# A change to a kernel

A Trainium2 kernel in raw Bass. Each change is traced through the code before it is run; then its result is given, and at the end why.

## The inputs

From the reference program:

~~~python
kernel_name = 'mk_audio_tower_d1_tok_audfeat2048_r4_aa2db9'
~~~

The reference program's inputs, by name, type and shape:

~~~text
x: float32 [64, 750, 1]
L0_tok_W: float32 [512, 128]
L0_tok_b: float32 [512]
L0_attn_Wq: float32 [512, 512]
L0_attn_Wk: float32 [512, 512]
L0_attn_Wv: float32 [512, 512]
L0_attn_Wo: float32 [512, 512]
L0_ffn_w_gate_up: float32 [4096, 512]
L0_ffn_w_down: float32 [512, 2048]
~~~

## The kernel

This version passes the check below. Parts that the changes do not touch are left out, as marked.

~~~python
from contextlib import ExitStack
import concourse.bass as bass
from concourse import mybir
F32 = mybir.dt.float32
F32R = mybir.dt.float32r
ALU = mybir.AluOpType
ACT = mybir.ActivationFunctionType
AX_X = mybir.AxisListType.X
P = 128
B, SEQ = 64, 750
PATCH, STRIDE = 128, 64
NPOS = len(range(0, SEQ - PATCH + 1, STRIDE))
TOK = NPOS * B
NT = TOK // P
D, H, HD = 512, 16, 32
KT = D // P
NG, GB, NQ = 2, 32, 4
HQ = H // NQ
DH = HQ * HD
INTER = 2048
NB = INTER // P
FW = 2 * KT * P + D
BR = 32
# ... lines 24 to 32 left out
PARTS = [(0, 4), (4, 8), (8, 10)]
ROTATE = [("k", 0, 0), ("k", 0, 1), ("q", 0, 0), ("q", 0, 1), ("k", 0, 2), ("q", 0, 2)]
PROJECT = ROTATE + [(x, g, n) for x, g in (("v", 0), ("k", 1), ("q", 1), ("v", 1)) for n in range(len(PARTS))]
DRAIN = [item for item in PROJECT if item not in ROTATE]
CHUNKS = [(0, 7), (7, 9)]
TURN = [(x, n) for n in range(len(PARTS)) for x in "kq"]
NORMS = [(0, t) for t in range(NT)] + [(1, t) for t in (1, 0, 2, 4, 3)]
LN2 = {t: n for n, (ln, t) in enumerate(NORMS) if ln == 1}
WHOLE = 2
UNITS = [(0, 1, (0, 4), (7, 6, 5, 4)), (0, 0, (0, 4), (3, 2, 1, 0)), (0, 2, (0, 2), (9, 8)),
         (1, 2, (2, 4), (9, 8)), (1, 4, (0, 4), (7, 6, 5, 4)), (1, 3, (0, 4), (3, 2, 1, 0))]
VALUES = [(unit[0], i) for unit in UNITS for i in unit[3]]
WO = [1, 0, 2, 4, 3]
POOL_SCORES = [(1, 5), (1, 7)]
POOL_VALUES = [(0, 9), (0, 8), (1, 8), (1, 7), (1, 4)]
SOFTMAX = [(0, 0, (0, 7)), (0, 0, (7, 10)), (0, 1, (4, 10)), (0, 1, (0, 4)),
# ... lines 49 to 56 stand in the diff
A, Z = 0, 1
FIRST, TILES = (0, 2), (2, 3)
GATE = (((5, 0), (6, 0)), ((5, 0), (7, 0)))
UP = (((5, 2 * P), (6, 2 * P)), ((6, 0), (0, 0)))
DOWN = ((0, 1), (2, 3, 4))
# ... lines 62 to 68 stand in the diff
def part_of(i):
    return next(n for n, (a, b) in enumerate(PARTS) if a <= i < b)
def columns(unit):
    _, t, (a, b), _ = UNITS[unit]
    return slice(P * t + GB * a, P * t + GB * b)
def audio_tower(nc, patches, w_tok, w_dims, b_tok, w_k, w_q, w_v, w_o, w_ffn, consts, out):
    ctx = ExitStack()
    with ctx:
        def sb(name, shape, dt=F32, stack=ctx):
            return stack.enter_context(nc.sbuf_tensor(name, shape, dt))
        def sem(name):
            return ctx.enter_context(nc.semaphore(name))
        def f32(ap):
            return ap.bitcast(F32)
        ps = ctx.enter_context(nc.psum_tensor("ps", [P, 8, 512], F32))
# ... lines 84 to 89 left out
        wo = sb("wo", [P, KT, D])
        whole_mem = ExitStack()
        whole = sb("whole", [P, 2, KT, TOK], F32, whole_mem)
        whole_mem.close()
        attn, xf = whole[:, 0], whole[:, 1, :, 0:2 * P]
        xT = sb("xT", [P, 2, KT, TOK], F32R)
        gu = sb("gu", [P, 2, 3 * P])
        h = sb("h", [P, NT, D])
        xn = sb("xn", [P, 2, D])
        stats = sb("stats", [P, NT, 6])
        mv = sb("mv", [P, NT, 2])
        var, half = sb("var", [P, NT, 1]), sb("half", [P, NT, 1])
        neghalf = sb("neghalf", [P, 1])
        warm = sb("warm", [P, 1])
        rs0, rs1, rstd = (sb(n, [P, NT, 1]) for n in ("rs0", "rs1", "rstd"))
        early_mem = ExitStack()
        pat = sb("pat", [P, TOK], F32, early_mem)
        wtok = sb("wtok", [P, D], F32, early_mem)
        dims = sb("dims", [P, KT, P + BR], F32, early_mem)
        centred = sb("centred", [P, KT, P + BR], F32, early_mem)
        average = sb("average", [P, P], F32, early_mem)
        fold = sb("fold", [P, 3, D], F32, early_mem)
        fold_hi, fold_bias = (sb(n, [P, 3, DH], F32R, early_mem) for n in ("fold_hi", "fold_bias"))
        fold_part = sb("fold_part", [P, 3, DH], F32, early_mem)
        quarter, pick = (sb(n, [P, P], F32R, early_mem) for n in ("quarter", "pick"))
        spread = sb("spread", [P, 3, DH], F32R, early_mem)
        sums = sb("sums", [P, 2, P], F32, early_mem)
        bias_raw = sb("bias_raw", [2 * BR, D], F32, early_mem)
        bias_hi, bias = (sb(n, [2 * BR, D], F32R, early_mem) for n in ("bias_hi", "bias"))
        share_raw = sb("share_raw", [2 * BR, P], F32, early_mem)
        share = sb("share", [2 * BR, P], F32R, early_mem)
        early_mem.close()
        wgu = sb("wgu", [P, 2, 2, 2 * KT * P], F32R)
        wd = sb("wd", [P, 2, 2, D], F32R)
        hT = sb("hT", [P, 2, 2, 3 * P], F32R)
        ob = sb("ob", [P, 3, D])
        silu = sb("silu", [P, 2, 3 * P])
        apart = sb("apart", [P, NT, NQ])
# ... lines 128 to 140 stand in the diff
        share_set, average_set, quarter_set, neghalf_set = (sem(n) for n in ("share_set", "average_set", "quarter_set", "neghalf_set"))
        bias_high, bias_low = sem("bias_high"), sem("bias_low")
        pick_set, sums_set, dma_spread = sem("pick_set"), sem("sums_set"), [sem(f"dma_spread{n}") for n in range(3)]
        mean_mm, centred_set = sem("mean_mm"), sem("centred_set")
        tok_mm, h_sb, ln_mv, ln_var, ln_pow, xn_ready = (sem(n) for n in ("tok_mm", "h_sb", "ln_mv", "ln_var", "ln_pow", "xn_ready"))
        apart_set, scale_mm, scale_sb = sem("apart_set"), sem("scale_mm"), sem("scale_sb")
        fold_mm, fold_sb, fold_bias_mm, fold_bias_hi, fold_bias_read, fold_bias_set = (
            sem(n) for n in ("fold_mm", "fold_sb", "fold_bias_mm", "fold_bias_hi", "fold_bias_read", "fold_bias_set"))
# ... lines 149 to 160 stand in the diff
        dma_down = [sem(f"dma_down{n}") for n in range(SLOTS)]
        minus_set, low_sum = sem("minus_set"), [sem(f"low_sum{n}") for n in range(3)]
        dve_step, xf_sb, xs_hi, xs_lo = (sem(n) for n in ("dve_step", "xf_sb", "xs_hi", "xs_lo"))
# ... lines 164 to 166 left out
        def mm3(pe, dst, lhs, rhs, first, last):
            for n, (a, b) in enumerate(((0, 0), (0, 1), (1, 0))):
                ins = pe.matmul(dst, lhs[a], rhs[b], start=first and n == 0, stop=last and n == 2)
            return ins
# ... lines 171 to 200 left out
        def sums_landed(eng, i):
            eng.wait_ge(low_sum[i % 3], 16 * ((i - S1) // 3 + 1))
        def store(eng, t, q, buffer):
            g, i = QUADRANTS[t][q]
            eng.dma_start(out[GB * g:GB * (g + 1), i, :], ob[GB * q:GB * (q + 1), buffer, :]).then_inc(dma_out, 16)
        block = ctx.enter_context(nc.Block())
        @block.sync
        def _(sp):
            sp.dma_start(pat[:, :], patches).then_inc(dma_pat, 16)
            sp.dma_start(wtok[:, :], w_tok).then_inc(dma_tok, 16)
            sp.dma_start(bias_raw[:, :], b_tok.broadcast_to([2 * BR, D])).then_inc(dma_bias, 16)
# ... lines 212 to 216 left out
            sp.dma_start(wo[:, :, :].rearrange("p k n -> p (k n)"), w_o).then_inc(dma_wo, 16)
# ... lines 218 to 227 left out
            def next_gate_up(i):
# ... lines 229 to 232 left out
                else:
                    sp.wait_ge(wgu_lo, i - S2 + 1)
# ... lines 235 to 243 left out
            for x in range(3):
                sp.wait_ge(fold_bias_mm, x + 1)
# ... lines 246 to 266 left out
            sp.wait_ge(dma_out, 16 * NQ * NT)
        @block.gpsimd
        def _(pool):
            def low(dst, src, hi, done):
                pool.tensor_tensor(dst, src, f32(hi), ALU.subtract).then_inc(done, 1)
# ... lines 272 to 275 left out
            def key_add(n):
# ... lines 277 to 279 left out
                pool.tensor_tensor(k_all[:, 0, a:b].rearrange("p i n -> p (i n)"), by_cos[:, m % 2, 0:DH * (b - a)],
                                   by_sin[:, m % 2, 0:DH * (b - a)], ALU.add).then_inc(key_sum, 1)
            def scores(g, i):
# ... lines 283 to 288 left out
            def spread_bias(x):
                pool.wait_ge(fold_bias_set, x + 1)
                for n in range(len(PARTS)):
                    pool.dma_start(spread[GB * n:GB * n + 2 * NQ, x], fold_bias[0:P:GB // 2, x]).then_inc(dma_spread[x], 16)
# ... lines 293 to 298 stand in the diff
            pool.memset(neghalf[:, :], -0.5).then_inc(neghalf_set, 1)
            pool.wait_ge(neghalf_set, 1)
# ... lines 301 to 306 left out
            key_add(2)
            spread_bias(1)
# ... lines 309 to 315 stand in the diff
            values(0, 8)
            low_weights(4)
            low_weights(5)
            scores(1, 5)
            low_weights(6)
            scores(1, 7)
            for i in range(7, S2):
                low_weights(i)
# ... lines 324 to 329 stand in the diff
            with pool.Fori(0, NB // SLOTS) as n:
                for u in range(SLOTS):
                    lo_down(SLOTS * n + u, u % 2, u)
        @block.scalar
        def _(act):
            def split_hi(dst, src, done):
                act.activation(dst, src, ACT.Copy).then_inc(done, 1)
            def embedded(t):
                act.wait_ge(tok_mm, t + 1)
                act.activation(h[:, t], ps[:, EMBED_BANK[t], :], ACT.Copy).then_inc(h_sb, 1)
            def folded(x):
                act.wait_ge(fold_mm, x + 1)
                act.activation(fold[:, x], ps[:, FOLD_BANK, :], ACT.Copy).then_inc(fold_sb, 1)
            def folded_bias(x):
                act.wait_ge(fold_bias_mm, x + 1)
                bank = ps[:, BIAS_BANK, 0:DH]
                split_hi(fold_hi[:, x], bank, fold_bias_hi)
                act.activation(fold_part[:, x], bank, ACT.Copy, scale=cut["low"]).then_inc(fold_bias_read, 1)
            def chunk_out(n):
# ... lines 349 to 352 left out
                act.activation(sums[0:rows, n], ps[0:rows, CHUNK_BANK[n], 0:P], ACT.Copy).then_inc(chunk_sb, 1)
# ... lines 354 to 360 left out
            def drain(item):
                x, g, n = item
                a, b = PARTS[n]
                at = PROJECT.index(item)
                act.wait_ge(project_mm, at + 1)
                src = ps[:, PROJECT_BANK[at], :]
                if x == "v":
                    act.wait_ge(scale_sb, g + 1)
                    for i in range(a, b):
                        last = act.activation(v_all[:, g, i], src[:, DH * (i - a):DH * (i - a + 1)], ACT.Copy, scale=scale[:, g, i:i + 1])
                else:
                    dst = {"k": k_all, "q": q_all}[x]
                    last = act.activation(dst[:, g, a:b].rearrange("p i n -> p (i n)"), src[:, 0:DH * (b - a)], ACT.Copy)
                last.then_inc(drained, 1)
            def hi_xT(n):
                t = NORMS[n][1]
                act.wait_ge(xnT_mm, n + 1 - NT)
                split_hi(xT[:, 0, :, P * t:P * (t + 1)],
                         ps[:, LN2_BANK[t], :].rearrange("p (k n) -> p k n", k=KT), xT_hi)
            def exponential(n):
                part = slice(*SOFTMAX[n][2])
                act.wait_ge(exp_in, n + 1)
                act.activation(pr[:, part], pr[:, part], ACT.Exp).then_inc(exp_out, 1)
# ... lines 384 to 391 stand in the diff
            def hi_gu(i, ring, slot):
                act.wait_ge(dma_stage[slot], stage_count(Z, i, slot))
                split_hi(wgu[:, ring, 0], stage[:, slot, 0:2 * KT * P], wgu_hi)
            def hi_whole():
                act.wait_ge(xf_sb, 2)
# ... lines 397 to 403 stand in the diff
            def hi_weights(i):
                slot = i % SLOTS
                act.wait_ge(dma_stage[slot], stage_count(A, i, slot))
                act.wait_ge(gu_mm[A], 2 * (i - 2 if i < S0 else i - 1))
                split_hi(gate_up_parts(i)[:, 0], stage[:, slot, 0:2 * KT * P], wgu_hi)
# ... lines 409 to 411 left out
            def hi_down(i, ring, slot):
                split_hi(wd[:, ring, 0], stage[:, slot, 2 * KT * P:FW], wd_hi)
            act.wait_ge(dma_bias, 16)
            split_hi(bias_hi[:, :], bias_raw[:, :], bias_high)
# ... lines 416 to 418 left out
            split_hi(quarter[:, :], cut["quarter"], quarter_set)
            split_hi(pick[:, :], cut["pick"], pick_set)
            folded(0)
# ... lines 422 to 436 stand in the diff
            exponential(2)
            exponential(3)
            for item in DRAIN[3:9]:
# ... lines 440 to 452 stand in the diff
                act.activation(silu[:, ring, 0:P * TILES[p]], ps[:, gate, at:at + P * TILES[p]], ACT.Silu).then_inc(silu_done[p], 1)
            def first_pass(i):
                silu_gate(A, i, i % 2)
                if i >= S0:
                    act.wait_ge(gu_prod[A], i + 1)
                    split_hi(hT[:, i % 2, 0, 0:2 * P], gu[:, i % 2, 0:2 * P], hT_hi)
            def second_pass(i, u, first=False, next_gu=True, next_down=True):
# ... lines 460 to 468 left out
                split_hi(hT[:, ring, 0], gu[:, ring], hT_hi)
                if next_down:
                    if not (isinstance(i, int) and i < 1):
                        act.wait_ge(down_mm[Z], i)
                        act.wait_ge(wd_lo, i + NS)
# ... lines 474 to 481 stand in the diff
            first_pass(3)
            minus_weights(6)
            hi_attn(2)
            for i in range(4, 8):
                first_pass(i)
                minus_weights(i + 3)
# ... lines 488 to 490 left out
            first_pass(9)
            hi_weights(12)
# ... lines 493 to 499 stand in the diff
            first_pass(13)
            hi_weights(15)
# ... lines 502 to 528 left out
        def _(dve):
            steps = [0]
            def step(ins):
                steps[0] += 1
                ins.then_inc(dve_step, 1)
                dve.wait_ge(dve_step, steps[0])
            def statistics(n):
# ... lines 536 to 538 left out
                else:
                    dve.wait_ge(wo_mm, WO.index(t) + 1)
# ... lines 541 to 544 left out
                dve.tensor_scalar(var[:, t], mv[:, t, 1:2], EPS, None, ALU.add).then_inc(ln_var, 1)
# ... lines 546 to 552 left out
            def normalise(n):
# ... lines 554 to 557 left out
                dve.tensor_scalar(xn[:, m % 2], h[:, t], mv[:, t, 0:1], rstd[:, t],
                                  ALU.subtract, ALU.mult).then_inc(xn_ready, 1)
# ... lines 560 to 562 left out
            def low(n):
                t = NORMS[n][1]
                cols = slice(P * t, P * (t + 1))
                dve.wait_ge(xT_hi, n + 1 - NT - WHOLE)
                dve.tensor_tensor(xT[:, 1, :, cols], ps[:, LN2_BANK[t], :].rearrange("p (k n) -> p k n", k=KT),
                                  f32(xT[:, 0, :, cols]), ALU.subtract).then_inc(xT_lo, 1)
            def bias_join(x):
                dve.wait_ge(fold_bias_hi, x + 1)
                dve.wait_ge(fold_bias_read, x + 1)
                dve.scalar_tensor_tensor(fold_bias[:, x], f32(fold_hi[:, x]), cut["sign"], fold_part[:, x], ALU.mult, ALU.add)\
                   .then_inc(fold_bias_set, 1)
            def tables(g):
                dve.wait_ge(scale_mm, g + 1)
                dve.tensor_copy(scale[:, g], ps[:, SCALE_BANK[g], 0:NPOS]).then_inc(scale_sb, 1)
                dve.wait_ge(scale_sb, g + 1)
                for table, angle in ((tcos, "cos"), (tsin, "sin")):
                    last = dve.tensor_tensor(table[:, g], cut[angle].rearrange("p (i d) -> p i d", d=HD),
                                             repeated(scale[:, g], 2, HD), ALU.mult)
                step(last)
            def rotation(src, g, part, buffer):
# ... lines 583 to 588 left out
                for n in range(2):
                    last = dve.tensor_tensor(halves[0][:, :, :, n], halves[1][:, :, :, 1 - n],
                                             repeated(angle[:, :, n], 2, HQ), ALU.mult)
                return by, last
            def rotate(x, n):
                m, at = ROTATE.index((x, 0, n)), PROJECT.index((x, 0, n))
                a, b = PARTS[n]
                dve.wait_ge(project_mm, at + 1)
# ... lines 597 to 601 left out
                if x == "q":
                    dve.wait_ge(rot_read, m + 1)
                    dve.tensor_tensor(q_all[:, 0, a:b].rearrange("p i n -> p (i n)"), by[0], by[1], ALU.add).then_inc(query_sum, 1)
            def turn(x, n):
# ... lines 606 to 613 left out
                dve.tensor_tensor(raw, by[0], by[1], ALU.add).then_inc(turned, 1)
            def scores(g, i):
# ... lines 616 to 620 left out
                score_reduce(i).then_inc(score_sum, 1)
# ... lines 622 to 632 left out
            def softmax_in(n):
# ... lines 634 to 638 left out
                else:
                    dve.wait_ge(score_sum, part[1])
# ... lines 641 to 644 left out
                dve.scalar_tensor_tensor(rows(pr, part), rows(sm, part), -BIG, repeated(flat, 2, NPOS),
                                         ALU.max, ALU.subtract).then_inc(exp_in, 1)
            def softmax_out(n):
# ... lines 648 to 652 left out
                last = dve.tensor_tensor(rows(pr, part), rows(pr, part), repeated(inverse, 2, NPOS), ALU.mult)
# ... lines 654 to 679 left out
            dve.memset(average[:, :], 1 / D).then_inc(average_set, 1)
# ... lines 681 to 693 left out
            bias_join(0)
# ... lines 695 to 700 left out
            bias_join(1)
# ... lines 702 to 705 left out
            for i in range(4, 8):
                early_products(i)
            rotate("k", 2)
# ... lines 709 to 721 stand in the diff
            softmax_in(3)
            softmax_out(2)
            values(0, 7, 6, 5, 4)
# ... lines 725 to 736 left out
            def lo_gu(i, ring, slot):
                dve.wait_ge(wgu_hi, i + (NL + 1))
                dve.tensor_tensor(wgu[:, ring, 1], stage[:, slot, 0:2 * KT * P], f32(wgu[:, ring, 0]), ALU.subtract)\
                   .then_inc(wgu_lo, 1)
            def up_product(p, i, ring):
                cols = slice(0, P * TILES[p])
                (up, at) = UP[p][ring]
                if p == A and i >= 2:
                    dve.wait_ge(down_mm[A], i - 1)
                dve.wait_ge(gu_mm[p], 2 * i + 2)
# ... lines 747 to 752 stand in the diff
            def low_weights(i):
                dve.wait_ge(wgu_hi, i - S2 + 1)
                parts = gate_up_parts(i)
                dve.tensor_tensor(parts[:, 1], stage[:, i % SLOTS, 0:2 * KT * P], f32(parts[:, 0]), ALU.subtract).then_inc(wgu_lo, 1)
            def low_weights_down(i):
                slot, ring = i % SLOTS, i % 2
                dve.wait_ge(wd_hi, i - S0 + 1)
                dve.tensor_tensor(wd[:, ring, 1], stage[:, slot, 2 * KT * P:FW], f32(wd[:, ring, 0]), ALU.subtract).then_inc(wd_lo, 1)
            def low_units(i):
                dve.wait_ge(hT_hi, i - S0 + 1)
                dve.tensor_tensor(hT[:, i % 2, 1, 0:2 * P], gu[:, i % 2, 0:2 * P], f32(hT[:, i % 2, 0, 0:2 * P]), ALU.subtract)\
# ... lines 764 to 766 left out
            def second_pass(i, u, next_gu=True):
# ... lines 768 to 770 left out
                dve.tensor_tensor(hT[:, ring, 1], gu[:, ring], f32(hT[:, ring, 0]), ALU.subtract).then_inc(hT_lo, 1)
                if next_gu:
                    lo_gu(i + 2, ring, (u + 2) % SLOTS)
            def tile_sum(p, u):
                dve.wait_ge(down_mm[p], NB + u)
                if p == Z and u < TILES[A]:
                    dve.wait_ge(dma_out, 16 * NQ * TILES[A])
# ... lines 778 to 783 stand in the diff
            scores(1, 1)
# ... lines 785 to 791 stand in the diff
            scores(1, 5)
            first_pass(4)
# ... lines 794 to 799 stand in the diff
            scores(1, 8)
            first_pass(7)
            scores(1, 9)
# ... lines 803 to 806 left out
            low_weights(11)
            first_pass(9)
            softmax_in(5)
            low_weights(12)
            first_pass(10)
            softmax_out(5)
            low_weights(13)
# ... lines 814 to 818 left out
            first_pass(13)
            low_weights(14)
# ... lines 821 to 827 stand in the diff
            statistics(LN2[3])
            normalise(LN2[3])
# ... lines 830 to 850 left out
        def _(pe):
# ... lines 852 to 855 left out
            def embed_bias(t):
                pe.wait_ge(bias_low, 2)
                pe.matmul(ps[:, EMBED_BANK[t], :], share[:, :], bias[:, :], start=False, stop=True).then_inc(tok_mm, 1)
# ... lines 859 to 862 left out
            def read_out(stage, n):
                if stage == "embedding":
                    pe.wait_ge(h_sb, n + 1)
                if stage == "fold":
                    pe.wait_ge(fold_sb, n + 1)
                if stage == "fold bias":
                    pe.wait_ge(fold_bias_read, n + 1)
                if stage == "scale":
                    pe.wait_ge(scale_sb, n + 1)
                if stage == "projection":
                    if n in ROTATE:
                        pe.wait_ge(rot_read, ROTATE.index(n) + 1)
                    else:
                        pe.wait_ge(drained, DRAIN.index(n) + 1)
                if stage == "chunk":
                    pe.wait_ge(chunk_sb, n + 1)
                if stage == "scores":
# ... lines 880 to 885 stand in the diff
                    pe.wait_ge(xT_lo, n + 1 - NT - WHOLE)
            def average_dims():
                pe.wait_ge(dma_dims, 16)
                for k in range(KT):
                    ins = pe.matmul(ps[:, MEAN_BANK, 0:P + BR], average[:, :], dims[:, k], start=k == 0, stop=k == KT - 1)
                ins.then_inc(mean_mm, 1)
            def fold_weight(x):
                pe.wait_ge(dma_stage[x], 16)
# ... lines 894 to 906 stand in the diff
                bank = PROJECT_BANK[PROJECT.index(item)]
                if last:
                    read_out(*last)
                pe.wait_ge(fold_sb, x + 1)
                for i in range(a, b):
# ... lines 912 to 919 stand in the diff
                dst = ps[:, PROJECT_BANK[PROJECT.index(item)], 0:DH * (b - a)].rearrange("p (i n) -> p i n", n=DH)
                pe.wait_ge(quarter_set, 1)
                pe.wait_ge(fold_bias_set, x + 1)
                pe.matmul(dst, quarter[:, :], repeated(fold_bias[:, x], 1, b - a), start=False, stop=True).then_inc(project_mm, 1)
            def project(item, last=None):
                project_tokens(item, last)
                project_bias(item)
            def project_biases(x, g):
                m = "kqv".index(x)
                pe.wait_ge(pick_set, 1)
                pe.wait_ge(dma_spread[m], 16 * len(PARTS))
                for n, (a, b) in enumerate(PARTS):
                    rows = slice(GB * n, GB * n + 2 * NQ)
                    dst = ps[:, PROJECT_BANK[PROJECT.index((x, g, n))], 0:DH * (b - a)].rearrange("p (i n) -> p i n", n=DH)
                    pe.matmul(dst, pick[rows, :], repeated(spread[rows, m], 1, b - a), start=False, stop=True).then_inc(project_mm, 1)
            def project_parts(x, g, *last):
                for n in range(len(PARTS)):
                    project_tokens((x, g, n), last[n])
                project_biases(x, g)
            def score_sums(n, last):
                a, b = CHUNKS[n]
                rows = HQ * (b * (b + 1) - a * (a + 1)) // 2
                pairs = prod[:, a * (a + 1) // 2:b * (b + 1) // 2].rearrange("p j (h d) -> p (j h) d", d=HD)
                read_out(*last)
                pe.wait_ge(product_set, b)
                for d in range(HD):
                    ins = pe.matmul(ps[0:rows, CHUNK_BANK[n], 0:P], pairs[:, :, d], cut["ident"],
                                    is_transpose=True, start=d == 0, stop=d == HD - 1)
                ins.then_inc(chunk_mm, 1)
            def score_place(n, last):
                a, b = CHUNKS[n]
                rows = HQ * (b * (b + 1) - a * (a + 1)) // 2
                read_out(*last)
                pe.wait_ge(chunk_sb, n + 1)
                pe.matmul(ps[:, SCORE_BANK[n], 0:HQ * NPOS * (b - a)], sums[0:rows + 1, n],
                          cut["place"][0:rows + 1, HQ * NPOS * a:HQ * NPOS * b], start=True, stop=True).then_inc(place_mm, 1)
            def spread_scale(g):
                for at, cols in ((0, apart[:, 0:3]),) if g == 0 else ((0, apart[:, 3:5]), (8, apart[:, 2, 2:4])):
                    if len(cols.shape) == 3:
                        cols = cols.rearrange("p t q -> p (t q)")
                    ins = pe.matmul(ps[:, SCALE_BANK[g], at:at + cols.shape[1]], cut["batch"], cols, start=at == 0, stop=at == 8 or g == 0)
                ins.then_inc(scale_mm, 1)
            def transposes(n, last):
                m, t = n - NT, NORMS[n][1]
                pe.wait_ge(xn_ready, m + 1)
                read_out(*last)
                for k in range(KT):
                    ins = pe.transpose(ps[:, LN2_BANK[t], P * k:P * (k + 1)], xn[:, m % 2, P * k:P * (k + 1)], cut["ident"])
                ins.then_inc(xnT_mm, 1)
            def value_sums(u, last):
                g, t, (a, b), queries = UNITS[u]
                read_out(*last)
                for i in queries:
                    pe.wait_ge(pv_pool if (g, i) in POOL_VALUES else pv_dve, value_number((g, i)))
                    dst = ps[:, UNIT_BANK[u], :].rearrange("p (k q b) -> p k q b", k=KT, q=NQ)[:, :, QUADRANTS[t].index((g, i))]
                    for j in range(i + 1):
                        ins = pe.matmul(dst, products(i)[:, j], cut["ident"], start=j == 0, stop=j == i, is_transpose=True)
                    ins.then_inc(pv_mm, 1)
            def project_out(t, units, last):
# ... lines 979 to 987 stand in the diff
            pe.wait_ge(dma_pat, 16)
            pe.wait_ge(dma_tok, 16)
# ... lines 990 to 992 left out
            embed_tokens(2)
            for t in range(3):
# ... lines 995 to 1000 stand in the diff
            project_bias(("k", 0, 1))
            pe.wait_ge(apart_set, 3)
            read_out("embedding", 1)
# ... lines 1004 to 1035 stand in the diff
                a, b = P * tiles[0], P * tiles[-1] + P
                if i >= S1:
                    pe.wait_ge(xs_lo, 1)
                    parts = gate_up_parts(i)
                    if i >= S2:
                        pe.wait_ge(wgu_lo, i - S2 + 1)
                    else:
                        sums_landed(pe, i)
                    for up, (bank, at) in enumerate((GATE[A][ring], UP[A][ring])):
                        for k in range(KT):
                            w = D * up + P * k
                            ins = mm3(pe, ps[:, bank, at + a:at + b], [parts[:, n, w:w + P] for n in range(2)],
                                      [xs[:, n, k] for n in range(2)], k == 0, k == KT - 1)
                        ins.then_inc(gu_mm[A], 1)
                    return
                pe.wait_ge(dma_stage[slot], stage_count(A, i, slot))
                for bank, at in (GATE[A][ring], UP[A][ring]):
                    for k in range(KT):
                        w = D * (at > 0) + P * k
                        ins = pe.matmul(ps[:, bank, at + a:at + b], stage[:, slot, w:w + P], xf[:, k, a:b],
                                        start=k == 0, stop=k == KT - 1)
                    if 0 in tiles:
                        ins.then_inc(gu_mm[A], 1)
            def down_whole(i):
# ... lines 1060 to 1066 left out
                for u in range(TILES[A]):
                    if i >= S0:
                        ins = mm3(pe, ps[:, DOWN[A][u], :], [hT[:, i % 2, n, P * u:P * (u + 1)] for n in range(2)],
                                  [wd[:, i % 2, n] for n in range(2)], False, last)
                    else:
                        ins = pe.matmul(ps[:, DOWN[A][u], :], gu[:, i % 2, P * u:P * (u + 1)], stage[:, i % SLOTS, 2 * KT * P:FW],
                                        start=i == 0, stop=False)
                    if last:
                        ins.then_inc(down_mm[A], 1)
                if not last:
                    ins.then_inc(down_mm[A], 1)
# ... lines 1078 to 1081 left out
            def gate_up(i, ring):
                pe.wait_ge(wgu_lo, i + (NL + 1))
                for up, (bank, col) in enumerate((GATE[Z][ring], UP[Z][ring])):
                    if up and isinstance(i, int) and i == 1:
                        pe.wait_ge(out_sb[A], 1)
                    for k in range(KT):
                        w = D * up + P * k
                        ins = mm3(pe, ps[:, bank, col:col + P * TILES[Z]], [wgu[:, ring, a, w:w + P] for a in range(2)],
                                  [xT[:, a, k, P * FIRST[Z]:TOK] for a in range(2)], k == 0, k == KT - 1)
                    ins.then_inc(gu_mm[Z], 1)
            def down(i, ring, first=False, last=False):
                pe.wait_ge(hT_lo, i + (NS + 1))
                pe.wait_ge(wd_lo, i + (NS + 1))
                for u in range(TILES[Z]):
                    ins = mm3(pe, ps[:, DOWN[Z][u], :], [hT[:, ring, a, P * u:P * (u + 1)] for a in range(2)],
                              [wd[:, ring, a] for a in range(2)], first, last)
                    if last:
                        ins.then_inc(down_mm[Z], 1)
# ... lines 1100 to 1113 stand in the diff
            read_out("scale", 1)
            down_whole(0)
            first_pass(2)
            first_pass(3)
            value_sums(2, ("projection", ("v", 1, 1)))
            for i in range(4, 14):
                first_pass(i)
            value_sums(3, ("wo", 0))
            value_sums(4, ("projection", ("v", 1, 2)))
            project_out(2, 4, ("projection", ("v", 1, 0)))
            value_sums(5, ("unit", 2))
            project_out(4, 5, ("unit", 3))
            project_out(3, 6, ("wo", 2))
# ... lines 1127 to 1131 left out
            transposes(LN2[3], ("wo", 4))
# ... lines 1133 to 1149 left out
def lay_out(x, L0_tok_W, L0_tok_b, L0_attn_Wq, L0_attn_Wk, L0_attn_Wv, L0_attn_Wo, L0_ffn_w_gate_up, L0_ffn_w_down):
# ... lines 1151 to 1162 left out
    scale = f(1.0) / np.sqrt(f(HD))
# ... lines 1164 to 1201 left out
~~~

## The check

Each version is built for the chip and then run in the instruction-level simulator with its race detector on. The run must end, and the outputs must be finite and agree with the reference within bounds. A version can fail by a data race, a semaphore race, a deadlock, NaN or inf, wrong values, a read of memory that it has not written, or a refusal by the build. The simulator fills memory that was never written with NaN and refuses most reads of bytes that still belong to an earlier tile.

## Change 1, to the kernel above

~~~diff
--- before.py
+++ after.py
@@ -49,8 +49,8 @@
            (1, 0, (0, 10)), (1, 1, (0, 10))]
 MASKED = [step for step in SOFTMAX if step[1] == 1]
 MEAN_BANK, FOLD_BANK, BIAS_BANK, EMBED_BANK, SCALE_BANK = 7, 0, 7, [4, 5, 6, 1, 2], [5, 0]
-PROJECT_BANK = [1, 2, 3, 5, 4, 6, 4, 1, 6, 0, 3, 2, 5, 4, 1, 7, 2, 4]
-CHUNK_BANK, SCORE_BANK = [1, 3], [2, 5]
+PROJECT_BANK = [1, 2, 3, 5, 4, 6, 0, 1, 2, 3, 4, 5, 6, 0, 1, 7, 2, 4]
+CHUNK_BANK, SCORE_BANK = [3, 4], [5, 6]
 UNIT_BANK = [5, 6, 2, 3, 4, 2]
 WO_BANK = {1: 3, 0: 1, 2: 7, 4: 3, 3: 7}
 LN2_BANK = {1: 3, 0: 1, 2: 4, 4: 2, 3: 3}
@@ -62,7 +62,7 @@
 SLOTS = 4
 NS = 2
 S0 = NB - NS
-S1, S2 = 4, 11
+S1, S2 = 2, 11
 NL = NB - S2
 def slot_of(g, i):
     return next((t, q) for t, tile in enumerate(QUADRANTS) for q, item in enumerate(tile) if item == (g, i))
@@ -128,13 +128,17 @@
         scale = sb("scale", [P, NG, NPOS])
         tcos, tsin = (sb(n, [P, NG, NPOS, HD]) for n in ("tcos", "tsin"))
         by_cos, by_sin = (sb(n, [P, 2, 4 * DH]) for n in ("by_cos", "by_sin"))
-        k_all, q_all, v_all = (sb(n, [P, NG, NPOS, DH]) for n in ("k_all", "q_all", "v_all"))
+        v_all = sb("v_all", [P, NG, NPOS, DH])
         prod = sb("prod", [P, NPOS * (NPOS + 1) // 2, DH])
         sm, pr, keep = (sb(n, [P, NPOS, HQ, NPOS]) for n in ("sm", "pr", "keep"))
         rowv = sb("rowv", [P, 2, NPOS, HQ])
         hvy = sb("hvy", [P, 3, HQ, NPOS])
         hvm = sb("hvm", [P, 2, HQ])
         xs = sb("xs", [P, 2, KT, 2 * P], F32R)
+        scored_mem = ExitStack()
+        k_all, q_all = (sb(n, [P, NG, NPOS, DH], F32, scored_mem) for n in ("k_all", "q_all"))
+        scored_mem.close()
+        wo_parts = sb("wo_parts", [P, 2, KT, D], F32R)
         dma_pat, dma_tok, dma_dims, dma_bias, dma_const = (sem(n) for n in ("dma_pat", "dma_tok", "dma_dims", "dma_bias", "dma_const"))
         dma_stage = [sem(f"dma_stage{n}") for n in range(4)]
         dma_out, dma_wo = sem("dma_out"), sem("dma_wo")
@@ -149,12 +153,13 @@
         product_set, chunk_mm, chunk_sb, place_mm, placed = (
             sem(n) for n in ("product_set", "chunk_mm", "chunk_sb", "place_mm", "placed"))
         xnT_mm, xT_hi, xT_lo = sem("xnT_mm"), sem("xT_hi"), sem("xT_lo")
+        tokens_mm = sem("tokens_mm")
         project_mm, rot_read, key_sum, query_sum, drained, turned = (
             sem(n) for n in ("project_mm", "rot_read", "key_sum", "query_sum", "drained", "turned"))
         score_pool, score_sum = sem("score_pool"), sem("score_sum")
         exp_in, exp_out = sem("exp_in"), sem("exp_out")
         probs, pv_dve, pv_pool, pv_mm = sem("probs"), sem("pv_dve"), sem("pv_pool"), sem("pv_mm")
-        attn_sb, wo_mm = sem("attn_sb"), sem("wo_mm")
+        attn_sb, attn_lo, wo_minus, wo_mm, dma_wo_low = (sem(n) for n in ("attn_sb", "attn_lo", "wo_minus", "wo_mm", "dma_wo_low"))
         gu_mm, silu_done, gu_prod, down_mm, out_sb = (
             [sem(f"{n}_{p}") for p in "ab"] for n in ("gu_mm", "silu_done", "gu_prod", "down_mm", "out_sb"))
         wgu_hi, wgu_lo, wd_hi, wd_lo, hT_hi, hT_lo = (sem(n) for n in ("wgu_hi", "wgu_lo", "wd_hi", "wd_lo", "hT_hi", "hT_lo"))
@@ -293,6 +298,9 @@
             def low_weights(i):
                 pool.wait_ge(minus_set, i - S1 + 1)
                 pool.dma_start(gate_up_parts(i)[:, 1], stage[:, i % SLOTS, 0:2 * KT * P], accum_op=ALU.add).then_inc(low_sum[i % 3], 16)
+            def low_wo():
+                pool.wait_ge(wo_minus, 1)
+                pool.dma_start(wo_parts[:, 1], wo[:, :, :], accum_op=ALU.add).then_inc(dma_wo_low, 16)
             def lo_down(i, ring, slot):
                 pool.wait_ge(wd_hi, i + (NS + 1))
                 low(wd[:, ring, 1], stage[:, slot, 2 * KT * P:FW], wd[:, ring, 0], wd_lo)
@@ -309,7 +317,9 @@
             spread_bias(2)
             power(3)
             power(4)
+            low_weights(2)
             power(LN2[1])
+            low_weights(3)
             power(LN2[0])
             pool.wait_ge(turned, 2)
             values(0, 9)
@@ -324,6 +334,7 @@
             values(1, 8)
             values(1, 7)
             values(1, 4)
+            low_wo()
             power(LN2[2])
             power(LN2[4])
             power(LN2[3])
@@ -384,8 +395,14 @@
             def hi_attn(u):
                 act.wait_ge(pv_mm, VALUES.index((UNITS[u][0], UNITS[u][3][-1])) + 1)
                 a, b = UNITS[u][2]
-                split_hi(attn[:, :, columns(u)],
+                split_hi(xT[:, 0, :, columns(u)] if u >= WHOLE else attn[:, :, columns(u)],
                          ps[:, UNIT_BANK[u], :].rearrange("p (k n) -> p k n", k=KT)[:, :, GB * a:GB * b], attn_sb)
+            def minus_wo():
+                act.wait_ge(dma_wo, 16)
+                act.wait_ge(score_sum, NPOS)
+                act.activation(wo_parts[:, 1], wo[:, :, :], ACT.Copy, scale=-1.0)
+            def hi_wo():
+                act.activation(wo_parts[:, 0], wo[:, :, :], ACT.Copy).then_inc(wo_minus, 1)
             def whole_tokens(t):
                 act.wait_ge(xnT_mm, LN2[t] + 1 - NT)
                 split_hi(xf[:, :, P * t:P * (t + 1)], ps[:, LN2_BANK[t], :].rearrange("p (k n) -> p k n", k=KT), xf_sb)
@@ -397,7 +414,13 @@
                 split_hi(xs[:, 0], xf, xs_hi)
             def minus_weights(i):
                 act.wait_ge(dma_stage[i % SLOTS], stage_count(A, i, i % SLOTS))
-                if i >= S1 + 3:
+                if i == S1:
+                    act.wait_ge(tok_mm, NT)
+                elif i == S1 + 1:
+                    act.wait_ge(tokens_mm, 1)
+                elif i == S1 + 2:
+                    act.wait_ge(project_mm, len(PROJECT))
+                else:
                     act.wait_ge(gu_mm[A], 2 * (i - 2))
                 act.activation(gate_up_parts(i)[:, 1], stage[:, i % SLOTS, 0:2 * KT * P], ACT.Copy, scale=-1.0)
                 act.activation(gate_up_parts(i)[:, 0], stage[:, i % SLOTS, 0:2 * KT * P], ACT.Copy).then_inc(minus_set, 1)
@@ -422,15 +445,15 @@
             folded_bias(0)
             folded(1)
             folded_bias(1)
+            folded(2)
             embedded(3)
             embedded(4)
-            folded(2)
-            folded_bias(2)
             chunk_out(0)
             place(0)
             exponential(0)
             chunk_out(1)
             place(1)
+            folded_bias(2)
             exponential(1)
             for item in DRAIN[:3]:
                 drain(item)
@@ -440,13 +463,14 @@
                 drain(item)
             act.wait_ge(neghalf_set, 1)
             act.activation(warm[:, :], neghalf[:, :], ACT.Silu)
+            minus_weights(2)
             hi_attn(0)
             hi_attn(1)
+            minus_weights(3)
             whole_tokens(1)
             whole_tokens(0)
+            hi_whole()
             drain(("v", 1, 0))
-            drain(("v", 1, 1))
-            drain(("v", 1, 2))
             def silu_gate(p, i, ring):
                 (gate, at) = GATE[p][ring]
                 act.wait_ge(gu_mm[p], 2 * i + (2 if p == A else 1))
@@ -474,8 +498,9 @@
                     act.wait_ge(dma_down[(u + 1) % SLOTS], down_count(Z, i + 1, (u + 1) % SLOTS))
                     hi_down(i + 1, 1 - ring, (u + 1) % SLOTS)
             first_pass(0)
-            hi_whole()
+            drain(("v", 1, 1))
             first_pass(1)
+            drain(("v", 1, 2))
             minus_weights(4)
             first_pass(2)
             minus_weights(5)
@@ -493,7 +518,9 @@
             first_pass(10)
             exponential(5)
             hi_weights(13)
+            minus_wo()
             first_pass(11)
+            hi_wo()
             first_pass(12)
             hi_weights(14)
             hi_weights_down(14)
@@ -709,13 +736,13 @@
             rotate("q", 2)
             early_products(8)
             early_products(9)
-            bias_join(2)
             dve.wait_ge(product_set, NPOS)
             step(last_scores(0, 5))
             softmax_in(0)
             step(last_scores(5, NPOS))
             softmax_out(0)
             softmax_in(1)
+            bias_join(2)
             softmax_out(1)
             heavy_keys()
             softmax_in(2)
@@ -747,6 +774,11 @@
                 dve.wait_ge(silu_done[p], i + 1)
                 dve.tensor_tensor(gu[:, ring, cols], silu[:, ring, cols], ps[:, up, at:at + P * TILES[p]], ALU.mult)\
                    .then_inc(gu_prod[p], 1)
+            def low_attn(u):
+                a, b = UNITS[u][2]
+                dve.wait_ge(attn_sb, u + 1)
+                dve.tensor_tensor(xT[:, 1, :, columns(u)], ps[:, UNIT_BANK[u], :].rearrange("p (k n) -> p k n", k=KT)[:, :, GB * a:GB * b],
+                                  f32(xT[:, 0, :, columns(u)]), ALU.subtract).then_inc(attn_lo, 1)
             def low_whole():
                 dve.wait_ge(xs_hi, 1)
                 dve.tensor_tensor(xs[:, 1], xf, f32(xs[:, 0]), ALU.subtract).then_inc(xs_lo, 1)
@@ -778,6 +810,7 @@
                 dve.tensor_tensor(ob[:, u], ps[:, DOWN[p][u], :], h[:, FIRST[p] + u], ALU.add).then_inc(out_sb[p], 1)
             turn("q", 0)
             first_pass(0)
+            low_whole()
             first_pass(1)
             turn("k", 1)
             scores(1, 0)
@@ -785,7 +818,6 @@
             first_pass(2)
             scores(1, 2)
             scores(1, 3)
-            low_whole()
             turn("q", 1)
             first_pass(3)
             scores(1, 4)
@@ -794,6 +826,7 @@
             scores(1, 6)
             turn("k", 2)
             first_pass(5)
+            low_attn(2)
             turn("q", 2)
             scores(1, 7)
             first_pass(6)
@@ -821,7 +854,10 @@
             low_weights_down(14)
             low_weights(15)
             low_weights_down(15)
+            low_attn(3)
+            low_attn(4)
             statistics(LN2[2])
+            low_attn(5)
             normalise(LN2[2])
             statistics(LN2[4])
             normalise(LN2[4])
@@ -880,6 +916,8 @@
                     pe.wait_ge(placed, n + 1)
                 if stage == "unit":
                     pe.wait_ge(attn_sb, n + 1)
+                    if n >= WHOLE:
+                        pe.wait_ge(attn_lo, n + 1 - WHOLE)
                 if stage == "wo":
                     pe.wait_ge(ln_mv, LN2[n] + 1)
                 if stage == "norm":
@@ -894,13 +932,15 @@
                 for k in range(KT):
                     ins = pe.matmul(ps[:, FOLD_BANK, :], centred[:, k, 0:P], stage[:, x, D * k:D * (k + 1)], start=k == 0, stop=k == KT - 1)
                 ins.then_inc(fold_mm, 1)
+            def fold_weight_bias(x, *chunks):
                 if x:
                     read_out("fold bias", x - 1)
-                for k in range(KT):
+                for k in chunks:
                     for q in range(NQ):
                         ins = pe.matmul(ps[GB * q:GB * (q + 1), BIAS_BANK, 0:DH], centred[:, k, P:P + BR],
                                         stage[:, x, D * k + DH * q:D * k + DH * (q + 1)], start=k == 0, stop=k == KT - 1)
-                ins.then_inc(fold_bias_mm, 1)
+                if KT - 1 in chunks:
+                    ins.then_inc(fold_bias_mm, 1)
             def project_tokens(item, last=None):
                 x, g, n = item
                 x, (a, b) = "kqv".index(x), PARTS[n]
@@ -912,8 +952,9 @@
                     t, q = slot_of(g, i)
                     col = P * t + GB * q
                     for q in range(NQ):
-                        pe.matmul(ps[GB * q:GB * (q + 1), bank, DH * (i - a):DH * (i - a + 1)], pat[:, col:col + GB],
-                                  fold[:, x, DH * q:DH * (q + 1)], start=i == a, stop=False)
+                        ins = pe.matmul(ps[GB * q:GB * (q + 1), bank, DH * (i - a):DH * (i - a + 1)], pat[:, col:col + GB],
+                                        fold[:, x, DH * q:DH * (q + 1)], start=i == a, stop=False)
+                return ins
             def project_bias(item):
                 x, g, n = item
                 x, (a, b) = "kqv".index(x), PARTS[n]
@@ -979,9 +1020,16 @@
                 pe.wait_ge(dma_wo, 16)
                 pe.wait_ge(attn_sb, units)
                 read_out(*last)
+                if units > WHOLE:
+                    pe.wait_ge(attn_lo, units - WHOLE)
+                    pe.wait_ge(dma_wo_low, 16)
                 for k in range(KT):
-                    ins = pe.matmul(ps[:, WO_BANK[t], :], attn[:, k, P * t:P * (t + 1)], wo[:, k],
-                                    start=k == 0, stop=k == KT - 1)
+                    if units > WHOLE:
+                        ins = mm3(pe, ps[:, WO_BANK[t], :], [xT[:, n, k, P * t:P * (t + 1)] for n in range(2)],
+                                  [wo_parts[:, n, k] for n in range(2)], k == 0, k == KT - 1)
+                    else:
+                        ins = pe.matmul(ps[:, WO_BANK[t], :], attn[:, k, P * t:P * (t + 1)], wo[:, k],
+                                        start=k == 0, stop=k == KT - 1)
                 ins.then_inc(wo_mm, 1)
             for n in range(8):
                 pe.matmul(ps[:, 3, 0:P], average[:, :], average[:, :], start=True, stop=True)
@@ -995,6 +1043,7 @@
                 embed_bias(t)
             pe.wait_ge(centred_set, 1)
             fold_weight(0)
+            fold_weight_bias(0, *range(KT))
             project_tokens(("k", 0, 0))
             project_tokens(("k", 0, 1))
             project_bias(("k", 0, 0))
@@ -1004,32 +1053,41 @@
             spread_scale(0)
             read_out("fold", 0)
             fold_weight(1)
+            fold_weight_bias(1, *range(KT))
             project(("q", 0, 0), ("fold", 0))
             project(("q", 0, 1), ("scale", 0))
             project_tokens(("k", 0, 2), ("embedding", 0))
             project_tokens(("q", 0, 2), ("embedding", 2))
             project_bias(("k", 0, 2))
             project_bias(("q", 0, 2))
+            read_out("fold", 1)
+            fold_weight(2)
             embed(3, ("projection", ("k", 0, 0)))
             embed(4, ("projection", ("k", 0, 1)))
-            read_out("fold", 1)
-            fold_weight(2)
-            score_sums(0, ("embedding", 3))
-            score_place(0, ("embedding", 4))
-            score_sums(1, ("projection", ("q", 0, 0)))
-            score_place(1, ("projection", ("q", 0, 1)))
-            project_parts("v", 0, ("projection", ("k", 0, 2)),
-                          ("chunk", 0), ("projection", ("q", 0, 2)))
-            project_parts("k", 1, ("fold", 2),
-                          ("chunk", 1), ("scores", 0))
-            project_parts("q", 1, ("scores", 1),
-                          ("projection", ("v", 0, 0)), ("projection", ("v", 0, 1)))
+            score_sums(0, ("projection", ("q", 0, 0)))
+            fold_weight_bias(2, 0, 1)
+            score_place(0, ("projection", ("q", 0, 1)))
+            score_sums(1, ("projection", ("k", 0, 2)))
+            fold_weight_bias(2, 2, 3)
+            score_place(1, ("projection", ("q", 0, 2)))
+            project_tokens(("v", 0, 0), ("fold", 2))
+            project_tokens(("v", 0, 1), ("embedding", 3))
+            project_tokens(("v", 0, 2), ("embedding", 4))
+            project_tokens(("k", 1, 0), ("chunk", 0))
+            project_tokens(("k", 1, 1), ("chunk", 1))
+            project_biases("v", 0)
+            project_tokens(("k", 1, 2), ("scores", 0))
+            project_biases("k", 1)
+            project_tokens(("q", 1, 0), ("scores", 1))
+            project_tokens(("q", 1, 1), ("projection", ("v", 0, 0)))
+            project_tokens(("q", 1, 2), ("projection", ("v", 0, 1)))
+            project_biases("q", 1)
+            project_tokens(("v", 1, 1), ("projection", ("v", 0, 2)))
+            value_sums(0, ("projection", ("k", 1, 2)))
             project_tokens(("v", 1, 0), ("fold bias", 2))
-            project_tokens(("v", 1, 1), ("projection", ("k", 1, 2)))
-            value_sums(0, ("projection", ("q", 1, 0)))
-            project_out(1, 1, ("projection", ("k", 1, 1)))
-            value_sums(1, ("projection", ("v", 0, 2)))
-            project_tokens(("v", 1, 2), ("projection", ("q", 1, 1)))
+            project_out(1, 1, ("projection", ("k", 1, 0)))
+            value_sums(1, ("projection", ("q", 1, 0)))
+            project_tokens(("v", 1, 2), ("projection", ("k", 1, 1))).then_inc(tokens_mm, 1)
             project_out(0, 2, ("projection", ("q", 1, 2)))
             def gate_up_whole(i, *tiles):
                 slot, ring = i % SLOTS, i % 2
@@ -1100,14 +1158,14 @@
                 if not last:
                     ins.then_inc(down_mm[Z], 1)
             transposes(LN2[1], ("wo", 1))
-            read_out("projection", ("k", 1, 0))
+            read_out("projection", ("q", 1, 1))
             pe.wait_ge(apart_set, NT)
             spread_scale(1)
-            project_biases("v", 1)
             pe.wait_ge(xf_sb, 1)
             gate_up_whole(0, 1)
             gate_up_whole(1, 1)
             transposes(LN2[0], ("wo", 0))
+            project_biases("v", 1)
             pe.wait_ge(xf_sb, 2)
             gate_up_whole(0, 0)
             gate_up_whole(1, 0)
~~~

### Trace

**Step 1. Hunks in order.**
- `PROJECT_BANK`, `CHUNK_BANK`, `SCORE_BANK` are remapped. `S1` goes from 4 to 2.
- `k_all`, `q_all` go to `scored_mem`, which is closed. `wo_parts` is allocated after it.
- New semaphores are `tokens_mm`, `attn_lo`, `wo_minus`, `dma_wo_low`.
- Pool gains `low_wo`, `low_weights(2)`, `low_weights(3)`.
- ACT: `hi_attn` writes `xT[:, 0]` for u >= 2. `minus_wo`, `hi_wo` are new. `minus_weights` has new waits. `folded_bias(2)`, `hi_whole` and the v drains move.
- DVE: `bias_join(2)` and `low_whole` move. `low_attn(2..5)` is added.
- PE: `fold_weight_bias` is split off, the projection order changes, `project_out` uses `mm3`, and `project_biases("v", 1)` comes later.

**Step 2. PSUM banks.** In `PROJECT` order: k0 parts 1, 2, 4; q0 parts 3, 5, 6; v0 0, 1, 2; k1 3, 4, 5; q1 6, 0, 1; v1 7, 2, 4.
- `score_sums(0)` takes bank 3 after q00. `score_place(0)` takes 5 after q01. `score_sums(1)` takes 4 after k02. `score_place(1)` takes 6 after q02.
- v00 follows fold 2 (bank 0). v01 and v02 follow embeddings 3 and 4 (banks 1, 2). k10 and k11 follow chunks 0 and 1. k12 and q10 follow scores 0 and 1. q11 follows v00 and q12 follows v01.
- v11 (2) follows v02. v10 (7) follows fold bias 2. v12 (4) follows k11. Unit 0 (5) follows k12, unit 1 (6) follows q10. `project_out(1)` (3) follows k10, `project_out(0)` (1) follows q12. The scale sums (0) follow q11.

Every named `read_out` matches the bank's last reader.

**Step 3. Open groups.** Does splitting tokens from biases break accumulation? v1 stays open in banks 7, 2, 4 until `project_biases("v", 1)`. The matmuls between use 5, 3, 1, 6 and 0. A `first_mm` clears only its own bank, as the Trainium skill states under PSUM, so the bits survive. `fold_weight_bias(2, 0, 1)` and `(2, 2, 3)` share bank 7 with only k == 0 starting. Biases still run v0, k1, q1, v1, so `project_mm` counts hold.

**Step 4. `wo_parts`.** It needs 2·4·512·4 = 16384 bytes. `k_all` plus `q_all` give 20480, so it fits in their place. `minus_wo` waits `score_sum` >= 10, after every g = 1 reduction, the Pool ones at 5 and 7 included; their inner waits are left out. `hi_wo` follows on ACT, then `wo_minus` leads to the accumulating Pool DMA, then `dma_wo_low` 16 to the PE. Accumulation is legal on the Pool queue.

**Step 5. Attention into `xT`.** `whole` is closed before `xT`, with equal shape, so `xT[:, 0]` is `attn` and `xf` is `xT[:, 1]` columns 0..255. `low_attn` writes columns 256 and up of part 1, clear of `xf`. `project_out(2, 4)` waits `attn_lo` 2, `(4, 5)` waits 3, `(3, 6)` waits 4, matching `low_attn` 3, 4 and 5.

**Step 6. Can the new Pool waits lock?** `low_weights(2)` needs `minus_set` 1, reached before `hi_attn(0)`. `low_weights(3)` needs 2, reached after `hi_attn(1)` and `tokens_mm`. Those need units 0 and 1, whose values are all DVE's; `power(LN2[1])` is ahead of it. No cycle is seen. `folded_bias(2)` waits behind `exponential(0)`, fed by `softmax_in(0)`, which precedes `bias_join(2)`. That is satisfiable.

**Step 7. Sum counts.** `(i - S1) // 3 + 1` gives 1, 1, 1 for i = 2, 3, 4 and 2 for i = 5, each on its own `low_sum[i % 3]`. `minus_weights(5)` waits `gu_mm` 6, pass 2 finished. It closes.

**Step 8. Where do the early weight parts land?** The early stack in bytes from its base:
- `pat` 0–2560, `wtok` to 4608, `dims` to 7168, `centred` to 9728, `average` to 10240, `fold` to 16384.
- `fold_hi` and `fold_bias` to 19456, `fold_part` to 20992, `quarter` to 21504, `pick` to 22016, `spread` to 23552, `sums` to 24576.

Over them lie `wgu[:, 0]` 0–8192, `wgu[:, 1]` 8192–16384, `wd` 16384–24576. The body of `gate_up_parts` is left out. Its shape is 8192 bytes and three are in rotation. `wd` as a whole has exactly that size and is free until pass 14. In `hi_weights`, `i - 1` from 14 on fits 12 and 14 sharing `wgu[:, 0]`, 13 and 15 sharing `wgu[:, 1]`. With `i % 3`, that puts i = 2 in `wd`.

**Step 9. Is `act.wait_ge(tok_mm, NT)` enough for i = 2?** ACT already met it in `embedded(4)`, so it adds nothing. `minus_weights(2)` runs after the q1 drains (`project_mm` 15) and before `hi_attn(0)`. Still to come on the PE are possibly `project_tokens` of v1, reading `pat` and `fold`, and certainly `project_biases("v", 1)`, reading `pick[rows, :]` and `spread[rows, m]`. The latter stands behind `transposes(LN2[0], ...)`, which needs attention copied after `minus_weights(2)`.

In `wd`, part 1 is 20480–24576. ACT writes `-w` over `pick` and `spread`, and Pool's `low_weights(2)` DMA adds into the same bytes. PE waits for that DMA only by `sums_landed` in pass 2, after the v1 biases. DMA write and PE read of `pick`/`spread` are unordered.

**Step 10. Would another of these regions save it?** In `wgu[:, 0]` the write meets `pat`, in `wgu[:, 1]` it meets `fold`, both read by v1 tokens. The new line for i = 3, `act.wait_ge(tokens_mm, 1)`, shows that those reads need a wait there; i = 2 has none. In the old program the first such write came after `drain(("v", 1, 2))`, which waited all 18 `project_mm`; that wait is what the move loses. Only a separate buffer declared in the left-out lines would close the question.

**Step 11. i = 3 and i = 4.** `tokens_mm` covers `pat` and `fold`; `project_mm` 18 covers `pick` and `spread`. Both close for `wgu`.

**Step 12. Weighing.** Banks, counts, `wo_parts` and `xT` close. The exposed place is `minus_weights(2)` with its DMA over early buffers still to be read by v1 projections. The expected first failure is a data race there, and wrong v1 values would follow. The unseen `gate_up_parts` body leaves real doubt.

Verdict before the run: it fails with a data race (chance of passing: 40 in 100).

### Result

The version failed with a data race.

~~~text
RaceCondition: Single-core race (core 0)
READ(spread) without proper synchronization with prior op WRITE(wd) that updates low_sum2 to 16, but this READ only waited on low_sum2 >= 0. The prior op is SDMA packets on SWDGE queue 0 (qPoolDynamic) engines 0,1,2,3,4,5,6,7,8,9,10,11,12,13,14,15 (#9 on engine 0).
Prior Instruction I-261 :  PL DMACopy wait:S[minus_set]>=1 out=[dt.float32r@wd_set+1024:[[2048, 128], [1, 1024]]] in=[dt.float32@stage_set+4096:[[8192, 128], [1, 1024]]] queue=qPoolDynamic mode=Copy oob_is_err=True cce_op=AluOpType.add single_packet=False ant_dge_precooked=False  update:S[low_sum2]+=16
Current Instruction I-2043 :  PE Matmult wait:S[dma_spread2]>=48 out=[dt.float32@ps_set+3584:[[4096, 128], [1, 512]]] in=[dt.float32r@spread_set+256:[[384, 8], [0, 4], [1, 128]], dt.float32r@pick_set:[[128, 8], [1, 128]]] start_tensor_calc=False stop_tensor_calc=True tile_size=(32, 128) tile_position=(0, 0)  update:S[project_mm]++1
~~~

## Trying a fix

Step 9 found it: PE's I-2043 reads `spread` in `project_biases("v", 1)`, unordered with Pool's I-261, `low_weights(2)`, writing `wd` after `minus_set` 1. The copies need `project_mm` 18; both engines' early calls must move behind the work leading to it, keeping 2 before 3.

~~~diff
--- before.py
+++ after.py
@@ -318,8 +318,8 @@
             power(3)
             power(4)
+            power(LN2[1])
+            power(LN2[0])
             low_weights(2)
-            power(LN2[1])
             low_weights(3)
-            power(LN2[0])
             pool.wait_ge(turned, 2)
             values(0, 9)
@@ -416,5 +416,5 @@
                 act.wait_ge(dma_stage[i % SLOTS], stage_count(A, i, i % SLOTS))
                 if i == S1:
-                    act.wait_ge(tok_mm, NT)
+                    act.wait_ge(project_mm, len(PROJECT))
                 elif i == S1 + 1:
                     act.wait_ge(tokens_mm, 1)
@@ -464,11 +464,11 @@
             act.wait_ge(neghalf_set, 1)
             act.activation(warm[:, :], neghalf[:, :], ACT.Silu)
-            minus_weights(2)
             hi_attn(0)
             hi_attn(1)
-            minus_weights(3)
             whole_tokens(1)
             whole_tokens(0)
             hi_whole()
+            minus_weights(2)
+            minus_weights(3)
             drain(("v", 1, 0))
             def silu_gate(p, i, ring):
~~~

ACT's wait for 18 orders both its copies and, through `minus_set`, the Pool DMA after the last v1 bias. The two powers and both `whole_tokens` now precede that wait, so the PE can reach the biases without a cycle. Counts of `minus_set` and `low_sum` stay. The remaining risk is a second fault hidden so far, in `wo_parts`, the `xT` halves or the left-out reuse of `stage`. Chance of passing: 77 in 100.

The patched version passed the check.

The run confirms that `project_mm` 18 ahead of both copies closes the fault without a deadlock; the patched version was not run on a chip. It cures the fault; both weight copies now come after the attention copies of units 0 and 1 and after the v1 projections. For Pool, the try's "must move" holds only while `project_biases("v", 1)` stands behind `transposes(LN2[1], ...)`; it could instead stand after v12's tokens. ACT's copy would even then have to stand behind `hi_attn(0)`, since `project_out(1, 1, ...)`, ahead of those tokens, waits for `attn_sb` 1. The try's "The copies need `project_mm` 18" is too wide: the fault is pass 2's copy over `spread`. If pass 3's parts lie in `wgu`, as step 11 takes it, `tokens_mm` was enough for them. Pass 3's copy now follows pass 2's wait on ACT, so its own `tokens_mm` wait is redundant.

## Why change 1 failed

The rule, that a read must be ordered with a reuse of its bytes, comes from the message. Before the change the first early parts were written after the v1 drains, whose wait covered all projections; `tok_mm` at `NT` covers the PE's work only up to the last embedding, which stands before every v1 projection. A chip would be harmed (not run): by the code, ACT overwrites the bias rows before PE reads them, so ordering the DMA alone would not save them.

The trace in hindsight. The forecast was right. Step 9 decided it, naming Pool's `low_weights(2)` DMA against the PE read in `project_biases("v", 1)`, which is the reported pair.

Step 8 rested on the left-out body of `gate_up_parts`; `wd_set+1024` and `low_sum2` in the message settle that i = 2 lands in `wd`. The doubt in step 10 about a separate buffer is settled too. Step 8's byte sums recount: `quarter` ends at 21504, `pick` at 22016, `spread` at 23552. Which `wgu` half passes 3 and 4 take is still inferred, and the inner waits of `scores` in step 4 stay unseen. The patched version passed, so the banks, `wo_parts` and `xT` that steps 2 to 5 closed hid no second fault that the check finds.

To carry over. When a write into overlaid memory is moved earlier, add up the byte ranges of both layouts and check that the write is ordered, by its own wait or by an earlier one, after the last use of each buffer beneath it, not merely after some earlier stage.
